# A change to a kernel

A Trainium2 kernel in raw Bass. Each change is traced through the code before it is run; then its result is given, and at the end why.

## The inputs

From the reference program:

~~~python
kernel_name = 'mk_seq_preln_d1_jaxref_r8_549cf1'
_drawn_inputs = setup_inputs
def setup_inputs(seed: int=0):
    np.random.seed(seed)
    _w = jnp.asarray
    def _L0_attn_setup():
        import jax, jax.numpy as jnp
        import numpy as np
        EPS = 1e-05
        HEADS = 16
        DIM_HEAD = 64
        SCALE = DIM_HEAD ** (-0.5)
        def _layernorm(x, g, b):
            mu = jnp.mean(x, axis=-1, keepdims=True)
            var = jnp.var(x, axis=-1, keepdims=True)
            return (x - mu) * jax.lax.rsqrt(var + EPS) * g + b
        key = jax.random.key(seed)
        ks = jax.random.split(key, 4)
        b, n, dim = (2, 256, 128)
        inner = HEADS * DIM_HEAD
        x = jax.random.normal(ks[0], (b, n, dim), dtype=jnp.float32)
        Wq = jax.random.normal(ks[1], (dim, inner), dtype=jnp.float32) * dim ** (-0.5)
        Wkv = jax.random.normal(ks[2], (dim, 2 * DIM_HEAD), dtype=jnp.float32) * dim ** (-0.5)
        Wo = jax.random.normal(ks[3], (inner, dim), dtype=jnp.float32) * inner ** (-0.5)
        return {'x': x, 'ln1_g': jnp.ones((dim,), jnp.float32), 'ln1_b': jnp.zeros((dim,), jnp.float32), 'Wq': Wq, 'Wkv': Wkv, 'Wo': Wo, 'ln2_g': jnp.ones((dim,), jnp.float32), 'ln2_b': jnp.zeros((dim,), jnp.float32)}
    _L0_attn_in = _L0_attn_setup()
    def _L0_ffn_setup():
        import jax, jax.numpy as jnp
        import numpy as np
        H = 128
        F = 512
        E = 8
        TOP_K = 2
        B, S = (1, 256)
        key = jax.random.key(seed)
        k0, k1, k2, k3 = jax.random.split(key, 4)
        hidden_states = jax.random.normal(k0, (B, S, H), dtype=jnp.float32)
        gate_w = jax.random.normal(k1, (E, H), dtype=jnp.float32) * 0.02
        gate_up_w = jax.random.normal(k2, (E, 2 * F, H), dtype=jnp.float32) * 0.02
        down_w = jax.random.normal(k3, (E, H, F), dtype=jnp.float32) * 0.02
        return {'hidden_states': hidden_states, 'gate_w': gate_w, 'gate_up_w': gate_up_w, 'down_w': down_w}
    _L0_ffn_in = _L0_ffn_setup()
    _d = {'L0_attn_x': _L0_attn_in['x'], 'L0_attn_ln1_g': _L0_attn_in['ln1_g'], 'L0_attn_ln1_b': _L0_attn_in['ln1_b'], 'L0_attn_Wq': _L0_attn_in['Wq'], 'L0_attn_Wkv': _L0_attn_in['Wkv'], 'L0_attn_Wo': _L0_attn_in['Wo'], 'L0_attn_ln2_g': _L0_attn_in['ln2_g'], 'L0_attn_ln2_b': _L0_attn_in['ln2_b'], 'L0_ffn_gate_w': _L0_ffn_in['gate_w'], 'L0_ffn_gate_up_w': _L0_ffn_in['gate_up_w'], 'L0_ffn_down_w': _L0_ffn_in['down_w']}
    _x0 = _d['L0_attn_x']
    _d['L0_attn_x'] = jax.random.normal(jax.random.fold_in(jax.random.key(seed), 1), (4, 512, 128), dtype=_x0.dtype)
    del _x0
    return _d
def setup_inputs(seed=0):
    import zlib
    import numpy as np
    out = dict(_drawn_inputs(seed))
    spreads = {'L0_attn_ln1_g': (1.0, 0.2),
     'L0_attn_ln1_b': (0.0, 0.1),
     'L0_attn_ln2_g': (1.0, 0.2),
     'L0_attn_ln2_b': (0.0, 0.1)}
    factors = {'L0_ffn_gate_w': 8.0, 'L0_ffn_gate_up_w': 8.0, 'L0_ffn_down_w': 8.0}
    for name, (base, spread) in spreads.items():
        noise = np.random.default_rng([zlib.crc32(name.encode()), seed]).standard_normal(out[name].shape)
        drawn = base * np.exp(spread * noise) if base else spread * noise
        out[name] = jnp.asarray(drawn.astype(out[name].dtype))
    for name, factor in factors.items():
        out[name] = (out[name] * factor).astype(out[name].dtype)
    return out
~~~

## The kernel

This version passes the check below. Parts that the changes do not touch are left out, as marked.

~~~python
from contextlib import ExitStack
import concourse.bass as bass
from concourse import mybir
F32 = mybir.dt.float32
F32R = mybir.dt.float32r
U32 = mybir.dt.uint32
ALU = mybir.AluOpType
ACT = mybir.ActivationFunctionType
AX_X = mybir.AxisListType.X
P = 128
HEADS = 16
DH = 64
EPS = 1e-5
UH = 8
UP = UH // 2
JT = 4
TOP_K = 2
Q_SLOTS = 10
SUM_SLOTS = 6
RAW_SLOTS = 5
SPREAD = 32
def attention_schedule(units):
    slots, lead = UH * JT, MAX_LEAD
    placed = []
    def place(slot, order, kind, u, a):
        placed.append((slot, order, (kind, u, a)))
    for n, kind in enumerate(IN_STEPS):
        place(FIRST_V_AT if kind in ("V", "VC") else -1000 + n, 4, kind, 0, 0)
        for b in range(1, units // 2):
            place(2 * slots * (b - 1) + IN_AT[n] + (LATER if b == 1 else 0), 4, kind, b, 0)
    for b in range(units // 2 - 1):
        at, lag = (AFTER_AT, 2) if b < units // 2 - 2 else (LATE_AFTER_AT, 0.25)
        for n, kind in enumerate(AFTER_STEPS):
            place(2 * slots * (b + 1) + at[n], 4, kind, b, 0)
        for n in range(TOP_K * JT if b < units // 2 - 2 else EARLY_SENDS):
            place(2 * slots * (b + 1) + at[AFTER_STEPS.index("PLACE")] + lag * n, 4.5, "SEND", b, n)
    for pair in range(units * UP):
        u, p = divmod(pair, UP)
        at = (-30, -11, *FIRST_Q_AT)[pair] if pair < 4 else 8 * pair - 19 - lead
        place(at, 3, "Q", u, p)
        place(at + 1, 3, "QHI", u, p)
        place(-8 if pair == 1 else at + 1, 4, "QLO", u, p)
        for jt in range(JT):
            place(8 * pair + PV_AT[jt], 2, "PV", u, p * JT + jt)
        place(8 * pair + PV_AT[-1] + 1, 1, "RAW", u, p)
    for n in range(units * slots):
        u, a = divmod(n, slots)
        place(n, 0, "EXP", u, a)
        place(n - 15 if n < 12 else (n - 12) // 2 if n < 32 else n - 16 - lead, 1, "MAX", u, a)
    for n, (head, _) in enumerate(shifts(units)):
        place(FIRST_SHIFT_AT[n] if n < 2 else JT * head - lead + 1, 3, "SHIFT", n, 0)
    for u in range(units):
        after = slots * (u + 1)
        if u < units - 1:
            place(after + SUM_AT[0], 5, "SUM", u, 0)
            place(after + SUM_AT[1], 5, "SUM", u, 1)
            for n, kind in enumerate(RECIP_STEPS):
                place(after + RECIP_AT[n], 5, kind, u, 0)
            place(after + CAST_AT, 5, "CAST", u, 0)
            for c in range(UP):
                place(after + NORM_AT[c], 5, "NORM", u, c)
                place(after + NORM_AT[c] + OUT_LAG, 5, "OUT", u, c)
        else:
            for c, at in enumerate(LAST_SUM_AT):
                place(after + at, 6, "SUM", u, c)
            for n, (kind, a) in enumerate(LAST_STEPS):
                place(after + LAST_SUM_AT[1] + 1, 9 + n, kind, u, a)
    return [step for _, _, step in sorted(placed, key=lambda entry: entry[:2])]
MAX_LEAD = 6
IN_STEPS = ("STAT0", "APPLY0", "XT", "XL", "K", "KL", "V", "VC")
IN_AT = (5, 14, 18, 18, 21, 22, 25, 26)
AFTER_AT = (29, 30, 33, 43, 51, 52, 54, 54, 55, 57, 58, 60, 63, 67, 69, 82, 84, 86, 88)
LATE_AFTER_AT = (29, 30, 33, 41, 45, 47, 48, 48, 49, 50, 52, 53, 54, 55, 56, 58, 59, 60, 61)
PV_AT = (6, 8, 9, 11)
NORM_AT = (14, 17, 19, 22)
OUT_LAG = 5
RECIP_STEPS = ("SUMS", "SPREAD", "RECIP", "GATHER")
RECIP_AT = (6, 6, 9, 9)
CAST_AT = 10.5
SUM_AT = (-7, 5)
LAST_SUM_AT = (-7, 4)
LAST_STEPS = (("SUMS", 0), ("SPREAD", 0), ("RECIP", 0), ("GATHER", 0), ("CAST", 0), ("NORM", 0), ("NORM", 1), ("OUT", 0),
              ("NORM", 2), ("OUT", 1), ("NORM", 3), ("OUT", 2), ("OUT", 3))
FIRST_Q_AT = (-3, 3)
FIRST_SHIFT_AT = (-7.5, 2)
FIRST_V_AT = 5
LATER = 8
VECTOR_HEADS = (7,)
WQ_PAIRS = (0, 1, 2, 4, 8)
BUSY = {"start": 20, "K": 8, "MAX": 5, "V": 3, "rows": 1}
def shifts(units):
    return [(0, 2), (2, 2)] + [(head, 4) for head in range(4, units * UH, 4)]
EXPERTS = 8
SLOT = P
ROW = P + 2
NOWHERE = 1 << 20
LIST_TILES = (9, 8)
FIRST_TILES = sum(LIST_TILES)
RAW_TILES = 6
EARLY_ROWS = 2
OPEN = 3
EARLY_SENDS = 0
AFTER_STEPS = ("YT", "YSTAT", "YADD", "XSTAT", "XNORM", "X3T", "LOGIT", "CHOOSE0", "CHOOSE1", "CHOOSE2",
               "CHOOSE3", "CHOOSE4", "CHOOSE5", "RANK", "PLACE", "LIST0", "LIST1", "LIST2", "LIST3")
def kernel_body(nc, x, ln1_g, ln1_b, wq, wkv, wo, ln2_g, ln2_b, gate_wT, gate_upT, downT,
                              eye, head_rows, sum_rows, low_parts, lower, out):
    NB, S, D = x.shape
    T = NB * S
    TPB = S // P
    E = gate_wT.shape[1]
    F = gate_upT.shape[2] // 2
    FC = F // P
    UNITS = NB * HEADS // UH
    PAIRS = HEADS // 2
    SCALE = float(DH) ** -0.5
    assert D == P and S == 4 * P and JT == TPB and UNITS == 2 * NB
    x_t = x.rearrange("b (p t) d -> b p t d", t=TPB)
    out_t = out.rearrange("b (p t) d -> b p t d", t=TPB)
    sorted_rows = nc.dram_tensor("sorted_rows", [(E + 1) * T, ROW], F32).ap()
    parts = nc.dram_tensor("parts", [TOP_K * T, P], F32).ap()
    recips = nc.dram_tensor("recips", [NB * HEADS // UH, UH * S], F32).ap()
    NT = (TOP_K * T + E * (SLOT - 1)) // SLOT
    REST = NT - FIRST_TILES
    JS = T // SLOT
    for count, batches in ((LIST_TILES[0], NB - 2), (FIRST_TILES, NB - 1)):
        assert count * SLOT < TOP_K * batches * S - E * (SLOT - 1) + SLOT
    LB = NB - 1
    FILLS = (E + 1) * T // S
    steps = attention_schedule(UNITS)
    shift_heads = shifts(UNITS)
    first_heads = [head for head, _ in shift_heads]
    last_unit = UNITS - 1
    with ExitStack() as whole:
        def sb(stack, name, shape, dt=F32):
            return stack.enter_context(nc.sbuf_tensor(name, shape, dt))
        def ps(stack, name, shape):
            return stack.enter_context(nc.psum_tensor(name, shape, F32))
        def sem(name):
            return whole.enter_context(nc.semaphore(name))
        ident = sb(whole, "ident", [P, P])
        minus_half = sb(whole, "minus_half", [P, TPB])
        stats = sb(whole, "stats", [P, TPB, 6])
        moments = sb(whole, "moments", [P, TPB, 2])
        var_eps = sb(whole, "var_eps", [P, TPB])
        rstd = sb(whole, "rstd", [P, TPB])
        neg_mean = sb(whole, "neg_mean", [P, TPB])
        offset = sb(whole, "offset", [P, TPB])
        x1 = sb(whole, "x1", [P, NB * TPB, P])
        yT = sb(whole, "yT", [P, S])
# ... lines 150 to 154 left out
        before = sb(whole, "before", [P, P])
# ... lines 156 to 237 left out
        def tile_in(k):
            return k if k < FIRST_TILES else FIRST_TILES + (k - FIRST_TILES) // 2
        def tiles_with(k):
            return sum(tile_in(n) == tile_in(k) for n in range(NT))
        count = {"dve": 0, "pool": 0, "ln": 0, "ln_pool": 0, "ln_dve": 0}
        def link(dve, ins):
            ins.then_inc(dve_own, 1)
            count["dve"] += 1
            dve.wait_ge(dve_own, count["dve"])
        def link_pool(pool, ins):
            ins.then_inc(pool_own, 1)
            count["pool"] += 1
            pool.wait_ge(pool_own, count["pool"])
        norm_of = {"STAT0": xn_ready, "YSTAT": y_normed, "XSTAT": x3_ready}
        applied = [(norm_of[kind], b + 2 if kind == "STAT0" else b + 1) for kind, b, _ in
                   [*steps, *((kind, LB, 0) for kind in AFTER_STEPS)] if kind in norm_of]
        def ln_moments(dve, tile):
            if count["ln_dve"]:
                dve.wait_ge(ln_rstd, count["ln_dve"])
            count["ln_dve"] += 1
            for t in range(TPB):
                last = nc.vector.bn_stats(stats[:, t, :], tile[:, t, :])
            link(dve, last)
            for t in range(TPB):
                last = nc.vector.bn_aggr(moments[:, t, :], stats[:, t, :])
            last.then_inc(ln_stats, 1)
        def ln_rsqrt(pool, twice=False):
            scale, add = (1.0 + EPS, EPS * EPS) if twice else (1.0, EPS)
            count["ln_pool"] += 1
            pool.wait_ge(ln_stats, count["ln_pool"])
            if count["ln_pool"] >= 2:
                pool.wait_ge(*applied[count["ln_pool"] - 2])
            nc.gpsimd.tensor_scalar(neg_mean[:, :], moments[:, :, 0], -1.0, 1.0, ALU.mult, ALU.mult)
            link_pool(pool, nc.gpsimd.tensor_scalar(var_eps[:, :], moments[:, :, 1], scale, add, ALU.mult, ALU.add))
            link_pool(pool, nc.gpsimd.tensor_tensor(rstd[:, :], var_eps[:, :], minus_half[:, :], ALU.pow))
            nc.gpsimd.tensor_tensor(offset[:, :], neg_mean[:, :], rstd[:, :], ALU.mult).then_inc(ln_rstd, 1)
        def ln_apply(act, dst, src, tiles=range(TPB)):
            count["ln"] += 1
            act.wait_ge(ln_rstd, count["ln"])
            for t in tiles:
                last = nc.scalar.activation(dst[:, t, :], src[:, t, :], ACT.Identity, bias=offset[:, t:t + 1],
                                            scale=rstd[:, t:t + 1])
            return last
        def after_bank_read(kind, b):
            return {"YT": (z_ready, b + 1), "X3T": (x3T_ready, b + 1), "LOGIT": (logit_less, b + 1),
                    "RANK": (rank_read, b + 1)}[kind]
        def after_tensor(pe, kind, b, bank):
            if kind == "YT":
# ... lines 286 to 294 left out
            if kind == "LOGIT":
# ... lines 296 to 301 left out
                last.then_inc(logit_mm, 1)
            if kind == "RANK":
                pe.wait_ge(picked_ready, b + 1)
                if b == 0:
# ... lines 306 to 337 left out
        def add_offset(pool, b):
            tiles = x1[:, b * TPB:(b + 1) * TPB, :]
            pool.wait_ge(xn_ready, b + 2)
            pool.wait_ge(consts2_in, 64)
            nc.gpsimd.tensor_tensor(tiles, tiles, b2[:, :].unsqueeze(1).broadcast_to([P, TPB, P]),
                                    ALU.add).then_inc(x1_offset, 1)
        def after_gpsimd(pool, kind, b):
            if kind in ("YSTAT", "XSTAT"):
                if b == LB:
                    count["ln_pool"] += 1
                    pool.wait_ge(ln_stats, count["ln_pool"])
                    nc.gpsimd.tensor_tensor(rstd[:, :], var_eps[:, :], minus_half[:, :], ALU.pow).then_inc(ln_rstd, 1)
                else:
                    ln_rsqrt(pool)
            if kind == "YADD" and b < LB:
# ... lines 353 to 357 left out
                nc.gpsimd.tensor_tensor(tiles, tiles, z[:, :, :], ALU.add).then_inc(y_added, 1)
            if kind == "PLACE":
                if b == 0:
                    pool.wait_ge(rows_filled, 16 * FILLS)
                else:
                    pool.wait_ge(rows_sent, 16 * TOP_K * TPB * b)
                link_pool(pool, nc.gpsimd.tensor_copy(xr[:, :, :, P + 1].bitcast(U32), ids[:, b, :, :]))
                pool.wait_ge(place_ready, b + 1)
                pool.wait_ge(x3_copied, b + 1)
        def send_rows(i):
            n, t = divmod(i, TPB)
            nc.gpsimd.indirect_dma_start(
                out=sorted_rows, out_offset=bass.IndirectOffsetOnAxis(ap=place_i[:, n, t:t + 1], axis=0),
                in_=xr[:, n, t, :], in_offset=None, bounds_check=E * T - 1,
                oob_is_err=False).then_inc(rows_sent, 16)
        def last_norms(dve, kind, tiles, bank):
            def moments_of(tile):
                for t in range(TPB):
                    last = nc.vector.bn_stats(stats[:, t, :], tile[:, t, :])
                link(dve, last)
                for t in range(TPB):
                    last = nc.vector.bn_aggr(moments[:, t, :], stats[:, t, :])
                link(dve, last)
                nc.vector.tensor_scalar(var_eps[:, :], moments[:, :, 1], EPS, None, ALU.add).then_inc(ln_stats, 1)
                count["ln_dve"] += 1
                link(dve, nc.vector.tensor_scalar(neg_mean[:, :], moments[:, :, 0], -1.0, None, ALU.mult))
# ... lines 384 to 412 left out
        def after_vector(dve, kind, b, bank):
# ... lines 414 to 418 left out
                ln_moments(dve, z)
            elif kind == "XSTAT":
                dve.wait_ge(y_added, b + 1)
                ln_moments(dve, tiles)
            if kind == "CHOOSE0":
                logits = bank[:, 0:TPB * E].rearrange("p (t e) -> p t e", e=E)
                dve.wait_ge(logit_mm, b + 1)
                link(dve, nc.vector.tensor_reduce(most[:, :], logits, AX_X, ALU.max))
                nc.vector.tensor_tensor(pr[:, :, :], logits, most[:, :].unsqueeze(2).broadcast_to([P, TPB, E]),
                                        ALU.subtract).then_inc(logit_less, 1)
            if kind == "CHOOSE1":
                dve.wait_ge(prob_exp, b + 1)
                link(dve, nc.vector.tensor_reduce(most[:, :], pr[:, :, :], AX_X, ALU.add))
                link(dve, nc.vector.reciprocal(over[:, :], most[:, :]))
                link(dve, nc.vector.tensor_tensor(pr[:, :, :], pr[:, :, :],
                                                  over[:, :].unsqueeze(2).broadcast_to([P, TPB, E]), ALU.mult))
            if kind == "CHOOSE2":
                other = pr[:, :, :].unsqueeze(2).broadcast_to([P, TPB, E, E])
                this = pr[:, :, :].unsqueeze(3).broadcast_to([P, TPB, E, E])
                nc.vector.tensor_tensor(cmp[:, :, :, :], other, this, ALU.is_gt)
                link(dve, nc.vector.tensor_tensor(eqs[:, :, :, :], other, this, ALU.is_equal))
                link(dve, nc.vector.tensor_tensor(eqs[:, :, :, :], eqs[:, :, :, :],
                                                  tri[:, :, :].unsqueeze(1).broadcast_to([P, TPB, E, E]), ALU.mult))
            if kind == "CHOOSE3":
                link(dve, nc.vector.tensor_tensor(cmp[:, :, :, :], cmp[:, :, :, :], eqs[:, :, :, :], ALU.add))
                link(dve, nc.vector.tensor_reduce(cnt[:, :, :], cmp[:, :, :, :], AX_X, ALU.add))
            if kind == "CHOOSE4":
                if b >= 1:
                    dve.wait_ge(rank_mm, b)
                nc.vector.tensor_scalar(picked[:, :, :], cnt[:, :, :], TOP_K - 0.5, None, ALU.is_lt)
                for n in range(TOP_K):
                    last = nc.vector.tensor_scalar(pick[:, n, :, :], cnt[:, :, :], float(n), None, ALU.is_equal)
                link(dve, last)
                if b >= 1:
                    link(dve, nc.vector.tensor_copy(upto[:, 0, :], upto[:, TPB, :]))
                else:
                    link(dve, nc.vector.memset(upto[:, 0, :], 0.0))
                for t in range(TPB):
                    last = nc.vector.tensor_tensor(upto[:, t + 1, :], upto[:, t, :], picked[:, t, :], ALU.add)
                    if t < TPB - 1:
                        link(dve, last)
                last.then_inc(picked_ready, 1)
            if kind == "CHOOSE5":
                link(dve, nc.vector.tensor_tensor(of_pick[:, :, :, :], pick[:, :, :, :],
                                                  pr[:, :, :].unsqueeze(1).broadcast_to([P, TOP_K, TPB, E]), ALU.mult))
                link(dve, nc.vector.tensor_reduce(share[:, :, :], of_pick[:, :, :, :], AX_X, ALU.add))
                link(dve, nc.vector.tensor_tensor(most[:, :], share[:, 0, :], share[:, 1, :], ALU.add))
                link(dve, nc.vector.reciprocal(over[:, :], most[:, :]))
                nc.vector.tensor_tensor(xr[:, :, :, P], share[:, :, :],
                                        over[:, :].unsqueeze(1).broadcast_to([P, TOP_K, TPB]), ALU.mult)
            if kind == "PLACE":
                dve.wait_ge(rank_mm, b + 1)
                if b == 0:
                    dve.wait_ge(consts_set, 1)
                counted = nc.vector.tensor_tensor(rank[:, :, :], bank[:, 0:TPB * E].rearrange("p (t e) -> p t e", e=E),
                                                  bases[:, :].unsqueeze(1).broadcast_to([P, TPB, E]), ALU.add)
                if b >= LB - 2:
                    link(dve, counted)
                    counted = nc.vector.scalar_tensor_tensor(
                        out=steps_more[:, :, :], in0=steps_of[:, :, :], scalar=float(SLOT - 1 if b < LB else 0),
                        in1=bank[:, TPB * E:(TPB + 1) * E].unsqueeze(2).broadcast_to([P, E, JS]), op0=ALU.add,
                        op1=ALU.is_lt)
                counted.then_inc(rank_read, 1)
                dve.wait_ge(rank_read, b + 1)
                link(dve, nc.vector.tensor_tensor(of_pick[:, :, :, :], pick[:, :, :, :],
                                                  rank[:, :, :].unsqueeze(1).broadcast_to([P, TOP_K, TPB, E]),
                                                  ALU.mult))
                link(dve, nc.vector.tensor_reduce(place_f[:, :, :], of_pick[:, :, :, :], AX_X, ALU.add))
                nc.vector.tensor_copy(place_i[:, :, :], place_f[:, :, :]).then_inc(place_ready, 1)
            if kind in ("LIST0", "LIST1", "LIST2", "LIST3") and b >= LB - 2:
                list_tiles(dve, kind, b - (LB - 2))
        def list_tiles(dve, kind, n):
            first = sum(LIST_TILES[:n])
            rest = n == len(LIST_TILES)
            count = REST if rest else LIST_TILES[n]
            links = [P, count, E]
            if kind == "LIST0":
                link(dve, nc.vector.tensor_reduce(more[:, :], steps_more[:, :, :], AX_X, ALU.add))
                if n:
                    link(dve, nc.vector.tensor_tensor(more[:, :], more[:, :], begun[:, 0:E], ALU.subtract))
                other = more[:, :].unsqueeze(1).broadcast_to([P, E, E])
                link(dve, nc.vector.tensor_tensor(cmp[:, 0, :, :], other, tri[:, :, :], ALU.mult))
                link(dve, nc.vector.tensor_reduce(more_upto[:, :], cmp[:, 0, :, :], AX_X, ALU.add))
                if not rest:
                    link(dve, nc.vector.tensor_scalar(taken[:, :], more_upto[:, :], -1.0, float(count), ALU.mult, ALU.add))
                    link(dve, nc.vector.scalar_tensor_tensor(out=taken[:, :], in0=taken[:, :], scalar=0.0,
                                                             in1=more[:, :], op0=ALU.max, op1=ALU.min))
                link(dve, nc.vector.tensor_tensor(more_upto[:, :], more_upto[:, :], more[:, :], ALU.add))
            if kind == "LIST1":
                link(dve, nc.vector.tensor_tensor(passed[:, 0:count, :], more_upto[:, :].unsqueeze(1).broadcast_to(links),
                                                  places[:, 0:count].unsqueeze(2).broadcast_to(links), ALU.is_le))
                link(dve, nc.vector.tensor_reduce(tile_e[:, 0:count], passed[:, 0:count, :], AX_X, ALU.add))
                if n:
                    link(dve, nc.vector.tensor_tensor(turned_from[:, :], begun[:, 1:E + 1], begun[:, 0:E], ALU.subtract))
                    link(dve, nc.vector.tensor_tensor(more[:, :], more[:, :], turned_from[:, :], ALU.subtract))
            if kind == "LIST2":
                link(dve, nc.vector.tensor_tensor(passed[:, 0:count, :], passed[:, 0:count, :],
                                                  more[:, :].unsqueeze(1).broadcast_to(links), ALU.mult))
# ... lines 517 to 521 left out
                if not rest:
                    link(dve, nc.vector.tensor_tensor(begun[:, 0:E], begun[:, 0:E], taken[:, :], ALU.add))
            if kind == "LIST3":
                link(dve, nc.vector.tensor_scalar(tile_j[:, 0:count], tile_j[:, 0:count], float(JS - 1), float(SLOT), ALU.min,
                                                  ALU.mult))
                link(dve, nc.vector.scalar_tensor_tensor(out=tile_j[:, 0:count], in0=tile_e[:, 0:count], scalar=float(T),
                                                         in1=tile_j[:, 0:count], op0=ALU.mult, op1=ALU.add))
                link(dve, nc.vector.tensor_scalar(tile_e[:, 0:count], tile_e[:, 0:count], float(E - 1), None, ALU.min))
                at = slice(first, first + count)
                nc.vector.tensor_copy(tile_at[:, 0, at], tile_e[:, 0:count])
                nc.vector.tensor_copy(tile_at[:, 1, at], tile_j[:, 0:count]).then_inc(tiles_ready, 1)
        tile_expert = []
        def load_expert(pe, k):
            tile_expert.append(pe.value_load(tile_at[0:1, 0, k:k + 1], min_val=0, max_val=E - 1))
        def load_gate_up(sp, e):
            sp.dma_start(raw_w[:, e * 2 * F:(e + 1) * 2 * F], gate_upT[e]).then_inc(w_in[e], 16)
        def load_rows(sp, k, dst):
            at = sp.value_load(tile_at[0:1, 1, k:k + 1], min_val=0, max_val=(E + 1) * T - SLOT)
            sp.dma_start(dst, sorted_rows[bass.ds(at, SLOT), :]).then_inc(xs_in[tile_in(k)], 16)
        names = """wkv_in wq_in wo_in ones_set wkv_split wq_split
            x_turned xnT_sb xh_ready xl_ready k_mm kh_ready kl_ready v_mm v_ready
# ... lines 543 to 551 left out
        def vector_sums(head):
            return head // UH == last_unit and head % UH in VECTOR_HEADS
# ... lines 554 to 556 left out
        def sums_done(eng, heads):
            eng.wait_ge(head_sum, sum(h < heads for h in gpsimd_heads))
            if any(h < heads for h in vector_heads):
                eng.wait_ge(vec_sum, sum(h < heads for h in vector_heads))
# ... lines 561 to 640 left out
        with ExitStack() as att:
# ... lines 642 to 660 left out
            prob = sb(att, "prob", [P, 4, JT, S])
            fold = sb(att, "fold", [P, 2, S])
            blank = raw_w[:, 0:TPB * ROW].rearrange("p (t c) -> p t c", c=ROW)
            idle_rows = q_hm[:, Q_SLOTS - 1, :]
            wq_raw = prob[:, 0, 0:2, :].rearrange("p a s -> p (a s)")
            wk_raw = prob[:, 1, 0, 0:P]
            wv_raw = prob[:, 1, 0, P:P + DH]
            max_ps = ps(att, "max_ps", [P, 2, S])
            s_ps = ps(att, "s_ps", [P, 2, S])
            blank_set = sem("blank_set")
            mrow_in = [sem(f"mrow_in{n}") for n in range(2)]
            def rows_came(eng, n):
                eng.wait_ge(mrow_in[n % 2], 16 * sum(heads // 2 for _, heads in shift_heads[n % 2:n + 1:2]))
            def k_bank(b):
                return pv_ps if b == 0 else q_ps
            block = att.enter_context(nc.Block())
            @block.sync
            def _(sp):
                sp.dma_start(x1[:, 0:TPB, :], x_t[0]).then_inc(x1_in[0], 16)
                for dst, src in ((ident[:, :], eye), (gcol[:, :], ln1_g.rearrange("(p o) -> p o", o=1)),
                                 (bcol[:, :], ln1_b.rearrange("(p o) -> p o", o=1)),
                                 (sumsel[:, :, :], sum_rows)):
                    sp.dma_start(dst, src).then_inc(consts_in, 16)
                sp.dma_start(wk_raw[:, 0:DH], wkv[:, 0:DH]).then_inc(wkv_in, 16)
                sp.dma_start(wk_raw[:, DH:P], wkv[:, 0:DH]).then_inc(wkv_in, 16)
                sp.dma_start(wv_raw, wkv[:, DH:2 * DH]).then_inc(wkv_in, 16)
                sp.dma_start(wq_raw, wq).then_inc(wq_in, 16)
                sp.dma_start(wof[:, :, :], wo.rearrange("(c p) n -> p c n", p=P)).then_inc(wo_in, 16)
                for b in range(1, NB):
                    sp.dma_start(x1[:, b * TPB:(b + 1) * TPB, :], x_t[b]).then_inc(x1_in[b], 16)
                for dst, src in ((g2[:, :], ln2_g.partition_broadcast(P)), (b2[:, :], ln2_b.partition_broadcast(P)),
                                 (gw[:, :], gate_wT), (tri[:, :, :], lower)):
                    sp.dma_start(dst, src).then_inc(consts2_in, 16)
                for kind, u, a in steps:
                    tail_sync(sp, kind, u)
                    if kind == "SHIFT":
                        head, heads = shift_heads[u]
                        sp.wait_ge(mrow_ready, u + 1)
                        if head >= Q_SLOTS:
                            sp.wait_ge(score_mm, (head + heads - Q_SLOTS) * JT)
                        for h in range(0, heads, 2):
                            slot = (head + h) % Q_SLOTS
                            first = (head % 4 + h) * JT
                            sp.dma_start(q_hm[DH:DH + 1, slot:slot + 2, :].bitcast(F32),
                                         mrow[first:first + 2 * JT, u % 2, :].bitcast(F32)).then_inc(mrow_in[u % 2], 16)
                        if u == 0:
                            sp.wait_ge(blank_set, 1)
                        for n in range(4 * u, min(4 * u + 4, FILLS)):
                            sp.dma_start(sorted_rows[n * S:(n + 1) * S, :].rearrange("(p r) c -> p r c", r=TPB),
                                         blank[:, :, :]).then_inc(rows_filled, 16)
                    if kind == "V" and u == NB - 1:
                        sp.wait_ge(rows_filled, 16 * FILLS)
                        for e in range(E):
                            load_gate_up(sp, e)
                sp.wait_ge(tiles_ready, 1)
                sp.wait_ge(rows_sent, 16 * TOP_K * TPB * (LB - 1))
                for k in range(EARLY_ROWS):
                    load_rows(sp, k, xs_early[:, k, :])
            @block.gpsimd
            def _(pool):
                nc.gpsimd.memset(idle_rows.bitcast(F32), 0.0).then_inc(idle_set, 1)
                nc.gpsimd.memset(minus_half[:, :], -0.5).then_inc(half_set, 1)
                pool.wait_ge(half_set, 1)
                def split(raw_ap, high, low, done):
                    link_pool(pool, nc.gpsimd.tensor_scalar(high, raw_ap, 1.0, 1.0, ALU.mult, ALU.mult))
                    nc.gpsimd.tensor_tensor(low, raw_ap, high.bitcast(F32), ALU.subtract).then_inc(done, 1)
                def set_constants(pool):
                    link_pool(pool, nc.gpsimd.memset(blank[:, :, :], 0.0))
                    nc.gpsimd.memset(blank[:, :, P + 1].bitcast(U32), NOWHERE).then_inc(blank_set, 1)
                    link_pool(pool, nc.gpsimd.memset(ones[:, :], 1.0))
                    nc.gpsimd.affine_select(out=before[:, :], in_=ones[:, :], pattern=[[1, P]],
                                            compare_op=ALU.is_gt, fill=0.0, base=0, channel_multiplier=-1)
                    nc.gpsimd.iota(ids[:, :, :, :], pattern=[[S, NB], [T, TOP_K], [1, TPB]], base=0,
                                   channel_multiplier=TPB)
                    nc.gpsimd.iota(bases[:, :], pattern=[[T, E]], base=0, channel_multiplier=0,
                                   allow_small_or_imprecise_dtypes=True)
                    nc.gpsimd.iota(steps_of[:, :, :], pattern=[[0, E], [SLOT, JS]], base=0,
                                   channel_multiplier=0, allow_small_or_imprecise_dtypes=True)
                    nc.gpsimd.memset(begun[:, :], 0.0)
                    nc.gpsimd.iota(places[:, :], pattern=[[1, REST]], base=0, channel_multiplier=0,
                                   allow_small_or_imprecise_dtypes=True).then_inc(consts_set, 1)
                for kind, u, a in steps:
                    if kind == "STAT0":
                        ln_rsqrt(pool, twice=True)
                    if kind == "STAT0" and u == 0:
                        pool.wait_ge(wkv_in, 48)
                        split(wk_raw, wkh[:, :], wkl[:, :], wkv_split)
                        split(wv_raw, wvh[:, :], wvl[:, :], wkv_split)
                        pool.wait_ge(wq_in, 16)
                        for first, end in zip(WQ_PAIRS, WQ_PAIRS[1:]):
                            part = slice(first * P, end * P)
# ... lines 752 to 785 left out
            def _(dve):
                nc.vector.memset(kly[DH:DH + 1, :, :].bitcast(F32), 1.0).then_inc(ones_set, 1)
                link(dve, nc.vector.memset(less_max[:, :, :].bitcast(F32), 0.0))
                for kind, u, a in steps:
# ... lines 790 to 799 left out
                    if kind == "XT":
                        dve.wait_ge(x_turned, b + 1)
                        if b == 0:
                            dve.wait_ge(consts_in, 64)
                        else:
                            dve.wait_ge(xh_ready, b)
                            dve.wait_ge(xl_ready, b)
# ... lines 807 to 824 left out
                    if kind == "MAX":
# ... lines 826 to 834 left out
                        nc.vector.tensor_reduce(less_max[:, group % 2, col:col + 1], max_ps[:, k % 2, :], AX_X,
                                                ALU.max, negate=True).then_inc(max_done, 1)
                    if kind == "SHIFT":
                        head, heads = shift_heads[u]
                        group = head // 4
# ... lines 840 to 847 left out
                    if kind == "EXP" and a % JT >= 1 and vector_sums(u * UH + a // JT):
# ... lines 849 to 852 left out
                        dve.wait_ge(exp_done, head * JT + jt + 1)
                        added = nc.vector.tensor_tensor(total, prob[:, head % 4, 0, :] if jt == 1 else total,
                                                        prob[:, head % 4, jt, :], ALU.add)
                        if jt < JT - 1:
                            link(dve, added)
                        else:
                            added.then_inc(vec_sum, 1)
                    tail_vector(dve, kind, u, a)
# ... lines 861 to 863 left out
            def _(act):
                for kind, u, a in steps:
                    b = u
                    if kind == "APPLY0":
                        if b >= 1:
                            act.wait_ge(x_turned, b)
                        ln_apply(act, xn, x1[:, b * TPB:(b + 1) * TPB, :],
                                 range(TPB // 2 if b == 0 else TPB)).then_inc(xn_ready, 1)
                    if kind == "XT":
                        act.wait_ge(xnT_sb, b + 1)
# ... lines 874 to 891 left out
                    if kind == "EXP":
# ... lines 893 to 898 left out
                        elif head >= 4 and jt == 0:
                            act.wait_ge(pv_mm, (head - 4) // 2 + 1)
                            if vector_sums(head - 4):
                                act.wait_ge(vec_sum, vector_heads.index(head - 4) + 1)
                            else:
                                act.wait_ge(prob_folded, gpsimd_heads.index(head - 4) + 1)
                        nc.scalar.activation(prob[:, head % 4, jt, :], s_ps[:, k % 2, :], ACT.Exp,
# ... lines 906 to 910 left out
            def _(pe):
                def product(dst, wh, wl, mh, ml, start, stop):
                    nc.tensor.matmul(dst, wh, mh, start=start, stop=False, skip_group_check=True)
                    nc.tensor.matmul(dst, wl, mh, start=False, stop=False, skip_group_check=True)
                    return nc.tensor.matmul(dst, wh, ml, start=False, stop=stop, skip_group_check=True)
                def bank_read(kind, u, a):
                    if kind in AFTER_STEPS:
                        return after_bank_read(kind, u)
                    return {"XT": (xnT_sb, u + 1), "K": (kl_ready, u + 1), "V": (v_ready, u + 1),
                            "Q": (q_lo, 2 * (u * UP + a + 1))}[kind]
                def keep_busy(times):
                    for _ in range(times):
                        nc.tensor.matmul(y_ps[:, :], idle_rows[:, 0:P], idle_rows, start=True, stop=True)
# ... lines 924 to 927 left out
                for kind, u, a in steps:
                    b = u // 2
                    if u == 0 and a == 0 and kind in BUSY:
                        keep_busy(BUSY[kind])
                    if kind in ("XT", "K", "V", "Q", "YT", "X3T", "LOGIT", "RANK") and (kind, u) != ("K", 0):
                        if in_bank:
                            pe.wait_ge(*bank_read(*in_bank))
# ... lines 935 to 1004 left out
                                                    prob[:, head % 4, jt, :], start=(jt == 0),
                                                    stop=(jt == JT - 1))
                        if jt == JT - 1:
                            last.then_inc(pv_mm, 1)
                    if (kind, u, a) == ("SUM", last_unit, 1):
                        pe.wait_ge(tiles_ready, 1)
                        for k in range(OPEN):
                            load_expert(pe, k)
                    tail_tensor(pe, kind, u, a)
                    if kind in AFTER_STEPS:
                        after_tensor(pe, kind, u, q_ps)
        with ExitStack() as moe:
            GU, DN = 2 * F, FC * P
            wh = sb(moe, "wh", [P, E * GU], F32R)
            wl = sb(moe, "wl", [P, E * GU], F32R)
            wd = sb(moe, "wd", [P, E * DN])
            EOW = 16
            xs_first = sb(moe, "xs_first", [P, FIRST_TILES - EARLY_ROWS, ROW])
            xeh = sb(moe, "xeh", [P, 2, P], F32R)
            xel = sb(moe, "xel", [P, 2, P], F32R)
            xe = sb(moe, "xe", [P, 2, P])
            gl = sb(moe, "gl", [P, 2, F])
            ha = sb(moe, "ha", [P, 2, F])
            ht = sb(moe, "ht", [P, 2, F])
            spare = sb(moe, "spare", [P, 1])
            xs_rest = psums[:, :, :].rearrange("p k c -> p (k c)")[:, 0:REST * ROW].rearrange("p (k c) -> p k c", c=ROW)
            eow = raw[:, :, :].rearrange("p k c -> p (k c)")[:, 0:EOW * P].rearrange("p (k c) -> p k c", c=P)
            part_in = raw_w[:, 0:NB * TOP_K * S].rearrange("p (b n t d) -> p b n t d", b=NB, n=TOP_K, t=TPB)
            gate_ps = ps(moe, "gate_ps", [P, 2, F])
            up_ps = ps(moe, "up_ps", [P, 2, F])
            ht_ps = q_ps
            xt_ps = pv_ps[:, 0:P]
            down_ps = sum_ps[:, 0:P]
            bank = y_ps
            def rows(k):
                if k < EARLY_ROWS:
                    return xs_early[:, k, :]
                return xs_first[:, k - EARLY_ROWS, :] if k < FIRST_TILES else xs_rest[:, k - FIRST_TILES, :]
            names = """wh_ready wd_in xt_mm xeh_ready xel_ready gate_mm up_mm gelu_done ha_ready ht_mm ht_ready
                eow_ready out_ready out_sent wl_ready wl_pool""".split()
            (wh_ready, wd_in, xt_mm, xeh_ready, xel_ready, gate_mm, up_mm, gelu_done, ha_ready, ht_mm, ht_ready,
             eow_ready, out_ready, out_sent, wl_ready, wl_pool) = [sem(n) for n in names]
            parts_sent = [sem(f"parts_sent{n}") for n in range(EOW)]
            parts_in = [sem(f"parts_in{b}") for b in range(NB)]
            BETWEEN = {"YT": 3, "YSTAT": 3, "YADD": 4, "XSTAT": 4, "XNORM": 5, "X3T": 6, "LOGIT": 6, "CHOOSE0": 6, "CHOOSE1": 7,
                       "CHOOSE2": 7, "CHOOSE3": 8, "CHOOSE4": 8, "RANK": 9, "CHOOSE5": 9, "PLACE": 9, "LIST0": 10, "LIST1": 11,
                       "LIST2": 11, "LIST3": 12}
            SEND_AT = 9
            ROW_SENDS = range(SEND_AT, SEND_AT + TOP_K * TPB * 2 // 3 + 1)
            assert SEND_AT >= BETWEEN["PLACE"] and EOW >= TOP_K * TPB + 4
            BEHIND = ("LOGIT",)
            def between(k):
                return [kind for kind in AFTER_STEPS if BETWEEN[kind] == k]
            def results_due(k):
                due = 0
                for turn in range(3, k + 1):
                    step = 1
                    if turn in ROW_SENDS:
                        step = 0
                    elif turn >= ROW_SENDS.stop:
                        step = 1 + (turn - ROW_SENDS.stop) % 2
                    due = min(due + step, turn - 2, NT)
                return due
            VECTOR_LOW = 3
            def low_gate_up(eng, e, done):
                eng.wait_ge(wh_ready, e + 1)
                cols = slice(e * GU, (e + 1) * GU)
                eng.tensor_tensor(wl[:, cols], raw_w[:, cols], wh[:, cols].bitcast(F32), ALU.subtract).then_inc(done, 1)
            def low_gate_up_pieces(pool, e):
                pool.wait_ge(wh_ready, e + 1)
                for n in range(2):
                    cols = slice(e * GU + n * F, e * GU + (n + 1) * F)
                    nc.gpsimd.tensor_tensor(wl[:, cols], raw_w[:, cols], wh[:, cols].bitcast(F32),
                                            ALU.subtract).then_inc(wl_pool, 1)
                    pool.wait_ge(wl_pool, 2 * (e - VECTOR_LOW) + n + 1)
            def sent(eng, k):
                eng.wait_ge(parts_sent[k % EOW], 16 * (k // EOW + 1))
            block2 = moe.enter_context(nc.Block())
            @block2.sync
            def _(sp):
                def load_down(e):
                    sp.dma_start(wd[:, e * DN:(e + 1) * DN].rearrange("p (c n) -> p c n", n=P),
                                 downT[e].rearrange("(c p) n -> p c n", p=P)).then_inc(wd_in, 16)
                tail_sync(sp, "SPREAD", last_unit)
                load_down(0)
                load_down(1)
                load_rows(sp, EARLY_ROWS, rows(EARLY_ROWS))
                tail_sync(sp, "GATHER", last_unit)
                for e in range(2, E):
                    load_down(e)
                tail_sync(sp, "CAST", last_unit)
                for k in range(EARLY_ROWS + 1, LIST_TILES[0]):
                    load_rows(sp, k, rows(k))
                for n, batches in ((1, NB - 1), (2, NB)):
                    first = sum(LIST_TILES[:n])
                    sp.wait_ge(tiles_ready, n + 1)
                    sp.wait_ge(rows_sent, 16 * TOP_K * TPB * batches)
                    for k in range(first, first + LIST_TILES[n] if n == 1 else NT):
                        load_rows(sp, k, rows(k))
                for k in range(NT - EOW, NT):
# ... lines 1105 to 1115 left out
                def send(k):
                    pool.wait_ge(eow_ready, k + 1)
                    nc.gpsimd.indirect_dma_start(
                        out=parts, out_offset=bass.IndirectOffsetOnAxis(ap=rows(k)[:, P + 1:P + 2].bitcast(U32), axis=0),
                        in_=eow[:, k % EOW, :], in_offset=None, bounds_check=TOP_K * T - 1,
                        oob_is_err=False).then_inc(parts_sent[k % EOW], 16)
# ... lines 1122 to 1137 left out
                def x_low(k):
                    dve.wait_ge(xeh_ready, k + 1)
                    if k >= 2:
                        dve.wait_ge(up_mm, k - 1)
                    nc.vector.tensor_tensor(xel[:, k % 2, :], xt_ps[:, :], xeh[:, k % 2, :].bitcast(F32),
                                            ALU.subtract).then_inc(xel_ready, 1)
                def hidden(k):
                    dve.wait_ge(gelu_done, k + 1)
                    dve.wait_ge(up_mm, k + 1)
                    if k >= 2:
                        dve.wait_ge(ht_mm, k - 1)
                    nc.vector.tensor_tensor(ha[:, k % 2, :], up_ps[:, k % 2, :], gl[:, k % 2, :],
                                            ALU.mult).then_inc(ha_ready, 1)
                def weigh(k):
                    dve.wait_ge(down_mm, k + 1)
                    if k >= EOW:
                        sent(dve, k - EOW)
                    nc.vector.tensor_scalar(eow[:, k % EOW, :], down_ps[:, :], rows(k)[:, P:P + 1], None,
                                            ALU.mult).then_inc(eow_ready, 1)
# ... lines 1157 to 1179 left out
            def _(act):
                def high_weights(e):
                    gate_up = slice(e * GU, (e + 1) * GU)
                    act.wait_ge(w_in[e], 16)
                    nc.scalar.activation(wh[:, gate_up], raw_w[:, gate_up], ACT.Copy).then_inc(wh_ready, 1)
                def x_high(k):
                    act.wait_ge(xt_mm, k + 1)
                    if k >= 2:
                        act.wait_ge(up_mm, k - 1)
                    nc.scalar.activation((xe if k < RAW_TILES else xeh)[:, k % 2, :], xt_ps[:, :],
                                         ACT.Copy).then_inc(xeh_ready, 1)
                def gelu(k):
                    act.wait_ge(gate_mm, k + 1)
                    if k >= 2:
                        act.wait_ge(ha_ready, k - 1)
                    nc.scalar.activation(gl[:, k % 2, :], gate_ps[:, k % 2, :], ACT.Gelu).then_inc(gelu_done, 1)
                def take_turned(k):
                    act.wait_ge(ht_mm, k + 1)
                    if k >= 2:
                        act.wait_ge(down_mm, k - 1)
                    nc.scalar.activation(ht[:, k % 2, :], ht_ps[:, :], ACT.Copy).then_inc(ht_ready, 1)
# ... lines 1201 to 1230 left out
            def _(pe):
                def turn_in(k):
                    if k == 0:
                        pe.wait_ge(raw_ready, UNITS * UP)
                    elif k <= RAW_TILES:
                        pe.wait_ge(xeh_ready, k)
                    else:
                        pe.wait_ge(xel_ready, k - RAW_TILES)
                    pe.wait_ge(xs_in[tile_in(k)], 16 * tiles_with(k))
                    nc.tensor.transpose(xt_ps[:, :], rows(k)[:, 0:P], ident[:, :]).then_inc(xt_mm, 1)
                def weights(k, of_each, first, width):
                    return bass.ds(tile_expert[k] * of_each + first, width)
                def times(dst, k, first):
                    cols = weights(k, GU, first, F)
                    if k < RAW_TILES:
                        return nc.tensor.matmul(dst, xe[:, k % 2, :], raw_w[:, cols], start=True, stop=True)
                    nc.tensor.matmul(dst, xeh[:, k % 2, :], wh[:, cols], start=True, stop=False)
                    nc.tensor.matmul(dst, xeh[:, k % 2, :], wl[:, cols], start=False, stop=False)
                    return nc.tensor.matmul(dst, xel[:, k % 2, :], wh[:, cols], start=False, stop=True)
                def turn_hidden(k):
                    pe.wait_ge(ha_ready, k + 1)
                    if k >= 1:
                        pe.wait_ge(ht_ready, k)
                    for c in range(FC):
                        part = slice(c * P, (c + 1) * P)
                        last = nc.tensor.transpose(ht_ps[:, part], ha[:, k % 2, part], ident[:, :])
                    last.then_inc(ht_mm, 1)
                def down(k):
                    pe.wait_ge(ht_ready, k + 1)
                    if k >= 1:
                        pe.wait_ge(eow_ready, k)
                    else:
                        pe.wait_ge(sums_copied, UNITS)
                    for c in range(FC):
                        last = nc.tensor.matmul(down_ps[:, :], ht[:, k % 2, c * P:(c + 1) * P],
                                                wd[:, weights(k, DN, c * P, P)], start=c == 0, stop=c == FC - 1)
                    last.then_inc(down_mm, 1)
                def between_step(kind):
                    if kind in ("X3T", "LOGIT", "RANK"):
                        pe.wait_ge(*after_bank_read({"X3T": "YT", "LOGIT": "X3T", "RANK": "LOGIT"}[kind], LB))
                    after_tensor(pe, kind, LB, bank)
                def gate(k):
                    if k < RAW_TILES:
                        pe.wait_ge(xeh_ready, k + 1)
                    else:
                        pe.wait_ge(xel_ready, k + 1 - RAW_TILES)
                    if k >= 2:
                        pe.wait_ge(gelu_done, k - 1)
                    times(gate_ps[:, k % 2, :], k, 0).then_inc(gate_mm, 1)
                def up(k):
                    if k >= 2:
                        pe.wait_ge(ha_ready, k - 1)
                    times(up_ps[:, k % 2, :], k, F).then_inc(up_mm, 1)
                def keep_busy(width):
                    nc.tensor.matmul(ht_ps[:, 0:width], ident[:, :], wof[:, 0:width // P, :].rearrange("p k c -> p (k c)"),
                                     start=True, stop=True)
# ... lines 1287 to 1306 left out
                for k in range(OPEN, NT + 2):
                    if k + 1 < NT:
                        turn_in(k + 1)
                    if k < NT:
                        if k in (LIST_TILES[0], FIRST_TILES):
                            pe.wait_ge(tiles_ready, 2 if k < FIRST_TILES else 3)
                        load_expert(pe, k)
                        if k == RAW_TILES:
# ... lines 1315 to 1344 left out
def kernel(**inputs):
# ... lines 1346 to 1349 left out
    def plain(name):
        return _np.ascontiguousarray(inputs[name])
    def turned(name, *axes):
        return _np.ascontiguousarray(_np.transpose(_np.asarray(inputs[name]), axes))
# ... lines 1354 to 1362 left out
    for name, a in data.items():
        arrays[f"in_{name}"] = a
        args.append(nc.dram_tensor(f"in_{name}", a.shape, _mybir.dt.from_np(a.dtype), kind="ExternalInput").ap())
    out = nc.dram_tensor("out_0", data["x"].shape, F32, kind="ExternalOutput").ap()
# ... lines 1367 to 1370 left out
~~~

## The check

Each version is built for the chip and then run in the instruction-level simulator with its race detector on. The run must end, and the outputs must be finite and agree with the reference within bounds. A version can fail by a data race, a semaphore race, a deadlock, NaN or inf, wrong values, a read of memory that it has not written, or a refusal by the build. The simulator fills memory that was never written with NaN and refuses most reads of bytes that still belong to an earlier tile.

## Change 1, to the kernel above

~~~diff
--- before.py
+++ after.py
@@ -48,7 +48,9 @@
         place(n, 0, "EXP", u, a)
         place(n - 15 if n < 12 else (n - 12) // 2 if n < 32 else n - 16 - lead, 1, "MAX", u, a)
     for n, (head, _) in enumerate(shifts(units)):
-        place(FIRST_SHIFT_AT[n] if n < 2 else JT * head - lead + 1, 3, "SHIFT", n, 0)
+        at = FIRST_SHIFT_AT[n] if n < 2 else JT * head - lead + 1
+        place(at, 3, "SHIFT", n, 0)
+        place(at, 6, "FILL", n, 0)
     for u in range(units):
         after = slots * (u + 1)
         if u < units - 1:
@@ -68,15 +70,15 @@
     return [step for _, _, step in sorted(placed, key=lambda entry: entry[:2])]
 MAX_LEAD = 6
 IN_STEPS = ("STAT0", "APPLY0", "XT", "XL", "K", "KL", "V", "VC")
-IN_AT = (5, 14, 18, 18, 21, 22, 25, 26)
-AFTER_AT = (29, 30, 33, 43, 51, 52, 54, 54, 55, 57, 58, 60, 63, 67, 69, 82, 84, 86, 88)
-LATE_AFTER_AT = (29, 30, 33, 41, 45, 47, 48, 48, 49, 50, 52, 53, 54, 55, 56, 58, 59, 60, 61)
+IN_AT = (5, 13, 16, 16, 21, 22, 25, 26)
+AFTER_AT = (29, 30, 33, 45, 51, 52, 54, 54, 55, 57, 58, 60, 61, 63, 65, 67, 69, 84, 88, 92, 95)
+LATE_AFTER_AT = (29, 30, 33, 40, 45, 47, 48, 48, 49, 50, 52, 53, 54, 54.5, 55, 55, 56, 58, 59, 60, 61)
 PV_AT = (6, 8, 9, 11)
-NORM_AT = (14, 17, 19, 22)
-OUT_LAG = 5
+NORM_AT = (17, 19, 21, 23)
+OUT_LAG = 4
 RECIP_STEPS = ("SUMS", "SPREAD", "RECIP", "GATHER")
 RECIP_AT = (6, 6, 9, 9)
-CAST_AT = 10.5
+CAST_AT = 11
 SUM_AT = (-7, 5)
 LAST_SUM_AT = (-7, 4)
 LAST_STEPS = (("SUMS", 0), ("SPREAD", 0), ("RECIP", 0), ("GATHER", 0), ("CAST", 0), ("NORM", 0), ("NORM", 1), ("OUT", 0),
@@ -101,7 +103,7 @@
 OPEN = 3
 EARLY_SENDS = 0
 AFTER_STEPS = ("YT", "YSTAT", "YADD", "XSTAT", "XNORM", "X3T", "LOGIT", "CHOOSE0", "CHOOSE1", "CHOOSE2",
-               "CHOOSE3", "CHOOSE4", "CHOOSE5", "RANK", "PLACE", "LIST0", "LIST1", "LIST2", "LIST3")
+               "CHOOSE3", "CHOOSE4", "CHOOSE5", "CHOOSE6", "CHOOSE7", "RANK", "PLACE", "LIST0", "LIST1", "LIST2", "LIST3")
 def kernel_body(nc, x, ln1_g, ln1_b, wq, wkv, wo, ln2_g, ln2_b, gate_wT, gate_upT, downT,
                               eye, head_rows, sum_rows, low_parts, lower, out):
     NB, S, D = x.shape
@@ -461,8 +463,10 @@
             if kind == "CHOOSE5":
                 link(dve, nc.vector.tensor_tensor(of_pick[:, :, :, :], pick[:, :, :, :],
                                                   pr[:, :, :].unsqueeze(1).broadcast_to([P, TOP_K, TPB, E]), ALU.mult))
+            if kind == "CHOOSE6":
                 link(dve, nc.vector.tensor_reduce(share[:, :, :], of_pick[:, :, :, :], AX_X, ALU.add))
                 link(dve, nc.vector.tensor_tensor(most[:, :], share[:, 0, :], share[:, 1, :], ALU.add))
+            if kind == "CHOOSE7":
                 link(dve, nc.vector.reciprocal(over[:, :], most[:, :]))
                 nc.vector.tensor_tensor(xr[:, :, :, P], share[:, :, :],
                                         over[:, :].unsqueeze(1).broadcast_to([P, TOP_K, TPB]), ALU.mult)
@@ -703,6 +707,7 @@
                             first = (head % 4 + h) * JT
                             sp.dma_start(q_hm[DH:DH + 1, slot:slot + 2, :].bitcast(F32),
                                          mrow[first:first + 2 * JT, u % 2, :].bitcast(F32)).then_inc(mrow_in[u % 2], 16)
+                    if kind == "FILL":
                         if u == 0:
                             sp.wait_ge(blank_set, 1)
                         for n in range(4 * u, min(4 * u + 4, FILLS)):
@@ -1047,7 +1052,8 @@
             parts_sent = [sem(f"parts_sent{n}") for n in range(EOW)]
             parts_in = [sem(f"parts_in{b}") for b in range(NB)]
             BETWEEN = {"YT": 3, "YSTAT": 3, "YADD": 4, "XSTAT": 4, "XNORM": 5, "X3T": 6, "LOGIT": 6, "CHOOSE0": 6, "CHOOSE1": 7,
-                       "CHOOSE2": 7, "CHOOSE3": 8, "CHOOSE4": 8, "RANK": 9, "CHOOSE5": 9, "PLACE": 9, "LIST0": 10, "LIST1": 11,
+                       "CHOOSE2": 7, "CHOOSE3": 8, "CHOOSE4": 8, "RANK": 9, "CHOOSE5": 9,
+                       "CHOOSE6": 9, "CHOOSE7": 9, "PLACE": 9, "LIST0": 10, "LIST1": 11,
                        "LIST2": 11, "LIST3": 12}
             SEND_AT = 9
             ROW_SENDS = range(SEND_AT, SEND_AT + TOP_K * TPB * 2 // 3 + 1)
~~~

### Trace

1. The hunks, in order.
- Hunk 1: a new step kind "FILL" is placed at the same slot as each SHIFT, with order 6. It touches the list `steps`.
- Hunk 2: new values for IN_AT (APPLY0 13, XT and XL 16), AFTER_AT and LATE_AFTER_AT (21 entries each), NORM_AT, OUT_LAG and CAST_AT. These reorder the program of every engine.
- Hunk 3: AFTER_STEPS gains "CHOOSE6" and "CHOOSE7", 21 names in all.
- Hunk 4: CHOOSE5 is cut in three. It touches `of_pick`, `share`, `most`, `over`, `xr[:, :, :, P]` and `dve_own`.
- Hunk 5: the fill DMAs into `sorted_rows` move from SHIFT to FILL on the sync queue. It touches `blank_set`, `rows_filled` and `blank` (a view of `raw_w`).
- Hunk 6: BETWEEN gains the two names, at turn 9.

2. Constants. NB=4, S=512, T=2048, UNITS=8, slots=32, lead=6, FILLS=9·2048/512=36, LB=3. The after-loop runs b=0,1,2. Batches 0 and 1 use AFTER_AT and batch 2 uses LATE_AFTER_AT, with base 64(b+1).

3. Do the names and slots line up? AFTER_AT gives YT29, YSTAT30, YADD33, XSTAT45, XNORM51, X3T52, LOGIT54, CHOOSE0 54, C1 55, C2 57, C3 58, C4 60, C5 61, C6 63, C7 65, RANK67, PLACE69, LIST0-3 at 84, 88, 92, 95. LATE_AFTER_AT gives XSTAT40, C4 53, C5 54, C6 54.5, C7 55, RANK55, PLACE56, LIST 58-61. Both tuples have 21 entries and never fall. Ties have equal keys, and the stable sort keeps the AFTER_STEPS order. `between(9)` gives C5, C6, C7, RANK, PLACE, and every name has a BETWEEN key, so no lookup fails.

4. FILL on the sync queue. SHIFT slots are -7.5, 2, then 4·head-5: n=2 at 11, n=3 at 27, up to n=8 (head 28) at 107. FILL n sends n=4u..min(4u+4,36), so FILL 8 sends the last four at slot 107, for a total of 16·36. The wait `sp.wait_ge(rows_filled, 16 * FILLS)` sits at V of u=3, slot 128+25=153, after all fills are issued. The GpSimd wait in PLACE b=0 sits at 133. The `blank_set` wait moved with the block and still precedes the first fill. At slots -7.5 and 2 nothing with order 3 to 6 shares the slot on the sync queue, apart from whatever `tail_sync` does with an unknown kind. `tail_sync` is left out. `blank` is still overwritten by `load_gate_up` only after the full count, so this hunk closes.

5. The CHOOSE split. Could another vector step between C5 and C7 write `of_pick`, `share`, `most` or `over`? C5 ends in a `link`, and C6 ends in a `link` on `most`. For b=0 the span is 125-129, for b=1 189-193, for b=2 246-247. The printed writers of `of_pick` are C5 and PLACE, and the printed writers of `most` are C0, C1 and C6, all in batch order. LIST steps of b=1 run at 212, 216, 220, 223 and use `more`, `cmp[:, 0]`, `passed`, `taken`, `begun`. `cmp` is next written by CHOOSE2 of b=2 at 192+51 or later, and `steps_more` by PLACE b=2 at 248, both after LIST0 at 212. The unlinked write of `xr[:, :, :, P]` precedes the linked steps of PLACE and `place_ready` as before. The write-after-read on `xr` against the previous batch's sends rests on lines left out (after_scalar); the new C7 comes later than the old C5 on the same queue and gains ordering from that, never less.

6. LIST3 of b=1 at 223 against the late batch. YT b=2 is at 221, YSTAT 222, YADD 225. The vector order is LIST2 220, YSTAT 222, LIST3 223. LIST3 touches only `tile_j`, `tile_e`, `tile_at`. `pe.wait_ge(tiles_ready, 1)` sits at SUM of the last unit, 260, and the sync wait is after the loop. LIST steps of b=2 run at 250-253, after 223, so `tiles_ready` still counts in order.

7. Layer-norm state (`stats`, `moments`, `rstd`, `offset`) is shared, so each statistic step has to be followed by its apply before the next one. Order of statistic steps: STAT0 b0; STAT0 b1 at 13, apply 21; STAT0 b2 at 69, apply 77; YSTAT b0 at 94; XSTAT b0 at 109, XNORM 115; STAT0 b3 at 133, apply 141; YSTAT b1 158; XSTAT b1 173, XNORM 179; YSTAT b2 222; XSTAT b2 232, XNORM 237. This is the old sequence, and `applied` is built from `steps`, so the counts agree. XSTAT moved by 2 and by 1 and still lies between YADD and XNORM.

8. The `q_ps` bank chain on TensorE: each user waits `bank_read(*in_bank)` for the previous one. Q steps from pair 4 on sit at 8·pair-25, that is 7, 15, 23, ... XT for b=2 moves from 82 to 80, between Q at 79 (QHI, QLO at 80) and Q at 87. On TensorE, XT waits on `q_lo` for that pair. QLO has order 4 at slot 80, as do XT and XL, and XT and XL were placed first, so the order at 80 is QHI, XT, XL, QLO.

9. Can that tie close a cycle? TensorE XT waits on `q_lo`=2(pair+1). The vector XT waits `x_turned`, which TensorE XT raises. The scalar XT waits `xnT_sb`, which the vector XT raises. If QLO is done on either of these engines, it now stands behind XT in that queue, and XT cannot finish until QLO is done. In the passing version XT sat at 82, 146 and 26, after QLO at 80, 144 and 24. In the new version XT sits at 80, 144 and 16+8=24, and Q at 23 has QLO at 24, so the tie holds first for b=1, at slot 24.

10. Who raises `q_lo`? The lines are left out. The printed facts narrow it. QLO finishes the reading of the PSUM bank, since `bank_read` for "Q" waits on `q_lo`. The Trainium skill, page "PSUM — Partial Sum Buffer", states that GpSimd and DMA cannot touch PSUM, so the reader is VectorE or ScalarE. The printed `x_low` shows the low part as a vector subtract of PSUM and the high part. Both engines have a printed XT step with a wait that traces back to `x_turned`. On VectorE: XT waits on `x_turned` ≥ 2, TensorE XT waits on `q_lo`, QLO is queued behind. On ScalarE: XT waits on `xnT_sb`, the same loop one link longer. Pair 6 has at=48-25=23, `place(at + 1, 4, "QLO", ...)` gives (24, 4), and XT b=1 gives 0+16+8=(24, 4), placed by the first loop. Either way the cycle closes.

11. Remaining places. APPLY0 at 21 still precedes XT at 24. CAST at after+11 follows GATHER at 9 and precedes NORM at 17. OUT falls at 21, 23, 25, 27, the last one as before, ahead of YT at 29. RANK b=0 at 131 and PLACE at 133 lie around no XT. No buffer grows and no operand is new.

12. Weighing. The FILL move and the CHOOSE split close on printed waits. The tie at slot 24 puts XT of batch 1 ahead of the QLO step that TensorE needs before it may transpose into `q_ps`, on the engine that has to run QLO. The cycle depends on program order only, so it holds on every schedule, and it comes before any later step. The remaining doubt is the unprinted update of `in_bank` and the QLO body. The run is expected to stop in a deadlock at XT of batch 1.

Verdict before the run: it deadlocks (chance of passing: 10 in 100).

### Result

The version deadlocked.

~~~text
DeadlockException: Deadlock detected!
simulate(): machine quiescent with 10 timeline(s) still parked — deadlock:
  Core 0: PE waits for DVE, DVE waits for PE.
  Core 0: PE is stuck at I-3496 (EventSemaphore, just before kernel.py:944): q_lo (Sem188) is 12 and must be >= 14. DVE I-1098 (TensorTensor, kernel.py:827) would add 1, but comes 2 instructions after I-1095, where DVE is stuck; 51 more instructions would add to it.
  Core 0: DVE is stuck at I-1095 (EventSemaphore, just before kernel.py:812): x_turned (Sem177) is 1 and must be >= 2. PE I-3500 (Matmult, kernel.py:944) would add 1, but comes 4 instructions after I-3496, where PE is stuck; 2 more instructions would add to it.
  Core 0: ACT is stuck at I-2289 (Activation, kernel.py:881): xnT_sb (Sem178) is 1 and must be >= 2. DVE I-1096 (TensorScalarPtr, kernel.py:812) would add 1, but comes 1 instruction after I-1095, where DVE is stuck; 2 more instructions would add to it.
  Core 0: SP is stuck at I-90 (DMACopy, kernel.py:708): mrow_ready (Sem192) is 3 and must be >= 4. DVE I-1113 (StreamTranspose, kernel.py:850) would add 1, but comes 12 instructions after I-1095, where DVE is stuck; 13 more instructions would add to
~~~

## Trying a fix

Steps 9 and 10 found it: PE's XT waits for `q_lo` 14, pair 6, at I-3496; the DVE waits for `x_turned` 2 at I-1095, ahead of I-1098. The new 16s in `IN_AT` must place XT and XL after each slot 8·pair-24; 17 suffices. The message's end is cut.

~~~diff
--- before.py
+++ after.py
@@ -71,5 +71,5 @@
 MAX_LEAD = 6
 IN_STEPS = ("STAT0", "APPLY0", "XT", "XL", "K", "KL", "V", "VC")
-IN_AT = (5, 13, 16, 16, 21, 22, 25, 26)
+IN_AT = (5, 13, 17, 17, 21, 22, 25, 26)
 AFTER_AT = (29, 30, 33, 45, 51, 52, 54, 54, 55, 57, 58, 60, 61, 63, 65, 67, 69, 84, 88, 92, 95)
 LATE_AFTER_AT = (29, 30, 33, 40, 45, 47, 48, 48, 49, 50, 52, 53, 54, 54.5, 55, 55, 56, 58, 59, 60, 61)
~~~

XT and XL of batches 1, 2 and 3 now stand at slots 25, 81 and 145. Each follows QLO at 24, 80 or 144, precedes the next Q by six slots, and precedes K by four. At 25 they precede SUM and at 81 and 145 NORM, both of order 5, as in the failing order. The remaining risk is the later NORM and OUT steps, whose left-out buffer waits this deadlock hid. Chance of passing: 80 in 100.

The patched version passed the check.

The run confirms that with XT and XL at 17 the whole schedule ends with correct values in the simulator; the patched version was not run on a chip. The patch cures the cycle and gives up one slot of the earlier start.

The cause's "must place XT and XL after each slot 8·pair-24" is too strong: a higher order at that slot would also follow QLO, and a slot ahead of that pair's Q, such as 22 in batch 1, would avoid this cycle too, since XT would then wait for the pair before. The forecast's "left-out buffer waits" was a guess; no fault showed there. No hunk was tested alone.

## Why change 1 failed

`steps` is sorted by `entry[:2]`, so steps of equal slot and order keep the order of placing, and the IN_STEPS loop places before the Q loop. The passing kernel has the same waits; its 18 kept XT two slots behind QLO.

A chip would hang too (not run): the Trainium skill, page "PSUM — Partial Sum Buffer", states that the VectorE queue is strict FIFO, so QLO cannot overtake the blocked wait.

The trace in hindsight. Steps 8 to 10 decided it, and they hold.

Step 5 is false in one number: `LATE_AFTER_AT` gives CHOOSE2 the slot 50, so batch 2 writes `cmp` at 192 + 50 = 242, not at 192 + 51 or later. That is still after LIST0 at 212, so the step's conclusion stands.

Step 10 rested on left-out lines for the engine of QLO; the message settles it as VectorE, a TensorTensor. It also settles the doubt of step 12 on `in_bank`: TensorE does wait for 14. Step 4 rested on the unprinted `tail_sync` and step 5 on `after_scalar`; the patched version keeps both hunks and passes the simulator, which settles them for the check alone.

To carry over. When a change moves a slot number in a schedule sorted by (slot, order), compute the new slot for every batch, offsets such as `LATER` included, and look for ties and for pairs of steps whose order has turned round. Where a moved step shares a PSUM bank with the previous user, check that the step releasing the bank still precedes it on each engine's queue.
